# A change to a kernel

A Trainium2 kernel in raw Bass. Each change is traced through the code before it is run; then its result is given, and at the end why.

## The kernel

This version passes the check below. Parts that the changes do not touch are left out, as marked.

~~~python
from contextlib import ExitStack
import concourse.bass as bass
from concourse import mybir
F32 = mybir.dt.float32
I32 = mybir.dt.int32
U32 = mybir.dt.uint32
F16 = mybir.dt.float16
ALU = mybir.AluOpType
ACT = mybir.ActivationFunctionType
AX_X = mybir.AxisListType.X
P = 128
EPS = 1e-5
NODE_BLOCK = 125
RUN = 5
WINDOWS = 25
HOT_WINDOWS = 4
STEPS = 25
FIRST_GROUP = 1
HIDDEN = 15
# ... lines 20 to 22 left out
def kernel_body(nc, x, src, dst, dst_src, w_gnn, b_gnn, U_i, V_i, b_i, U_c, V_c, b_c, U_o, V_o, b_o, out):
    N, D = x.shape
    E = src.shape[0]
    H = U_i.shape[1]
    DH = D // P
    HH = H // P
    CHUNKS = N // STEPS
    NB = NODE_BLOCK
    BLOCKS = N // NB
    GROUPS_S = STEPS // RUN
    ROWS = NB // RUN
    EDGE_ROWS = 125
    EDGE_COLS = E // EDGE_ROWS
    WIN_EDGES = P
    NW = BLOCKS * WINDOWS
    WIN_BATCHES = GROUPS_S
    WIN_ROWS = CHUNKS
# ... lines 40 to 52 left out
    x1_dram = nc.dram_tensor("x1_dram", (N, D), F32, kind="Internal").ap()
    ORDER_S = [(FIRST_GROUP + g) % GROUPS_S for g in range(GROUPS_S)]
    ORDER = [RUN * k + s for s in ORDER_S for k in range(RUN)]
    with ExitStack() as ctx:
# ... lines 57 to 62 left out
        x_sb = sb("x_sb", [NB, BLOCKS, D])
# ... lines 64 to 66 left out
        def early(parts, n, dt=F32):
            a = gx_flat[0:parts, at[0]:at[0] + n]
# ... lines 69 to 75 left out
        before = early(EDGE_ROWS, NW)
# ... lines 77 to 87 left out
        assert at[0] <= 2 * RUN * MT * CHUNKS
        at[0] = 2 * RUN * MT * CHUNKS
# ... lines 90 to 92 left out
        at[0] = 2 * RUN * MT * CHUNKS
# ... lines 94 to 98 left out
        inside = early(P, KEYS_WIDE)
        low_key = early(P, KEYS_WIDE)
        at[0] = max(at[0], after_rows)
        U_sb = early(P, DH * 3 * H).rearrange("p (d n h) -> p d n h", d=DH, n=3)
# ... lines 103 to 109 stand in the diff
        line = h_flat[0:NB, 0:BLOCKS * LINE // 2].bitcast(F16).rearrange("p (j f) -> p j f", f=LINE)
        at[0] = 0
        def general(n, dt=F32):
            at[0] += n
            a = h_flat[0:EDGE_ROWS, at[0] - n:at[0]]
# ... lines 115 to 138 left out
        ident = sb("ident", [P, P])
# ... lines 140 to 163 left out
        TB = 2
# ... lines 165 to 173 left out
        gap = sb("gap", [P, 2, HH, CHUNKS - 1])
# ... lines 175 to 177 left out
        bank = [ps(f"bank{i}", [P, 512]) for i in range(8)]
# ... lines 179 to 185 left out
        ps_out = bank[2:5]
# ... lines 187 to 243 left out
        x1_stored = sem("x1_stored")
        z2_ready = sem("z2_ready")
# ... lines 246 to 278 left out
        c_ready = [sem(f"c_ready{i}") for i in range(2)]
# ... lines 280 to 288 left out
        x1_back = sem("x1_back")
        hT_ready = sem("hT_ready")
        out_ready = sem("out_ready")
        out_done = sem("out_done")
        out_again = sem("out_again")
        DONE = 3 * STEPS - RUN * FIRST_GROUP
        LAST_ROUND = DONE - STEPS
        POST = DONE - HIDDEN
        def slot_of(t):
            return (t - 1 + RUN * FIRST_GROUP) % STEPS
        def ends_round(t):
            return slot_of(t) == STEPS - 1 and t < DONE
        def c_before(t):
            return C_START if slot_of(t) == 0 else slot_of(t) % RUN
        def c_after(t):
            return C_START if ends_round(t) else (slot_of(t) + 1) % RUN
        def h_before(t):
            return h_start[:, :, :] if slot_of(t) == 0 else h_after(t - 1)
# ... lines 307 to 325 stand in the diff
        FINISH_AT, NORM_AT, TURN_AT, HIGH_AT, LOW_AT = (17, 2), (10, 3), (8, 3), (12, 3), (1, 4)
        ROUND = 3.0 * 2.0 ** 22
        BATCHES = [(RUN * g + b, min(RUN * g + b + TB, RUN * (g + 1))) for g in range(GROUPS_S)
                   for b in range(0, RUN, TB)]
# ... lines 330 to 332 left out
        def out_group(w):
            j, i = divmod(w, WINDOWS)
            k = next(k for k, e in enumerate(OUT_ENDS) if i < e)
            return j * len(OUT_ENDS) + k, i - OUT_STARTS[k], i == OUT_ENDS[k] - 1
        def gates_at(j, i):
            return [(b, (j0, j1), u) for b, (j0, j1) in enumerate(BATCHES) for u in range(UNITS)
                    if (j, i) == divmod((j1 + 2) * WINDOWS + 20 + 6 * u, WINDOWS)]
        def early_turn(j, i, at_i, behind=0):
            t = j - behind - 3 - RUN
            return t if i == at_i and 1 <= t <= HIDDEN else 0
        E_SEED, E_PRODUCTS, E_GATE, E_OUT, E_OUT_GATE, E_TANH = 1, 4, 8, 12, 15, 19
        E_CELL, E_STATE = (21, 0), (9, 1)
        def tiles_of(eng, one):
            one(0, 0)
            with eng.Fori(0, (EDGE_COLS - 3) // 2) as i:
                one(i * 2 + 1, 1)
                one(i * 2 + 2, 0)
# ... lines 350 to 358 stand in the diff
                    with eng.Fori(0, CHUNKS) as r:
                        rounds(r * STEPS + POST, r + 1)
                if outputs:
                    outputs()
        block = ctx.enter_context(nc.Block())
# ... lines 364 to 370 stand in the diff
            for c in range(BLOCKS // X_CHUNK):
                js = slice(c * X_CHUNK, (c + 1) * X_CHUNK)
                for r in range(RUN):
                    sp.dma_start(x_sb[parts(r), js, :], x_rows[c, r, :, :, :]).then_inc(x_in[c], 16)
            sp.wait_ge(line_ready, BLOCKS)
# ... lines 376 to 395 stand in the diff
                        sp.dma_start(x_sb[parts(r), RUN * k:RUN * (k + 1), :], x_rows[k, r, :, :, :]).then_inc(g_in, 16)
                sp.dma_start(g_dst, dst.rearrange("(r c) -> r c", c=EDGE_COLS)).then_inc(g_in, 16)
                sp.dma_start(g_src, src.rearrange("(r c) -> r c", c=EDGE_COLS)).then_inc(g_in, 16)
# ... lines 399 to 413 stand in the diff
            n_later = len(later)
            nc.gpsimd.iota(row_thr[:, 0:n_later * CHUNKS], pattern=[[RUN, n_later], [STEPS, CHUNKS]],
                           base=RUN * FIRST_GROUP, channel_multiplier=0,
                           allow_small_or_imprecise_dtypes=True).then_inc(iotas, 1)
            nc.gpsimd.iota(row_thr[:, n_later * CHUNKS:NW], pattern=[[RUN, GROUPS_S - n_later], [STEPS, CHUNKS]],
                           base=0, channel_multiplier=0, allow_small_or_imprecise_dtypes=True).then_inc(iotas, 1)
            nc.gpsimd.iota(col_thr[:, 0:n_later], pattern=[[RUN, n_later]], base=RUN * FIRST_GROUP,
                           channel_multiplier=STEPS, allow_small_or_imprecise_dtypes=True).then_inc(iotas, 1)
            nc.gpsimd.iota(col_thr[:, n_later:GROUPS_S], pattern=[[RUN, GROUPS_S - n_later]], base=0,
                           channel_multiplier=STEPS, allow_small_or_imprecise_dtypes=True).then_inc(iotas, 1)
            nc.gpsimd.memset(ones[:, :], 1.0).then_inc(consts, 1)
            nc.gpsimd.memset(ident[:, :], 0.0).then_inc(ident_zero, 1)
            pool.wait_ge(ident_zero, 1)
            nc.gpsimd.affine_select(out=ident[:, :], in_=ident[:, :], compare_op=ALU.not_equal, fill=1.0, base=0,
# ... lines 428 to 435 left out
            for b in range(WIN_BATCHES):
                pool.indirect_dma_start(
                    win_rows[:, b, :], None, dst.rearrange("(r c) -> r c", c=EDGE_COLS),
                    bass.IndirectOffsetOnAxis(ap=row_i[:, b:b + 1].bitcast(U32), axis=0),
                ).then_inc(win_rows_in[b], 16)
            def weights_top(n, n0, n1):
                pool.wait_ge(w_max_ready, n)
                nc.gpsimd.partition_all_reduce(w_top[:, n0:n1], w_max[:, n0:n1], P, bass.bass_isa.ReduceOp.max
# ... lines 444 to 452 left out
            def root(turn, j):
                y, t, v = rstd[:, j:j + 1], newton[:, j:j + 1], var_eps[:, j:j + 1]
                def link(ins):
                    roots[0] += 1
                    ins.then_inc(root_seq, 1)
                    pool.wait_ge(root_seq, roots[0])
                pool.wait_ge(guess_ready, turn + 1)
                for n in range(3):
# ... lines 461 to 463 left out
                    last = nc.gpsimd.tensor_tensor(y, y, t, ALU.mult)
                    if n < 2:
                        link(last)
                last.then_inc(root_ready, 1)
            def early_old_part(t):
# ... lines 469 to 472 left out
                nc.gpsimd.tensor_tensor(hc_w, h16[:, 0, :, :], c_st[:, c_before(t), :, :], ALU.mult).then_inc(e_hc, 1)
# ... lines 474 to 479 left out
            def low_part(q, h, seen):
# ... lines 481 to 483 left out
                nc.gpsimd.tensor_tensor(h16[:, 1, :, c0:c1], h[:, :, c0:c1], h16[:, 0, :, c0:c1],
                                        ALU.subtract).then_inc(lo_ready[q], 1)
# ... lines 486 to 489 left out
            pool.wait_ge(e_hi, HIDDEN)
            for t in range(HIDDEN + 1, DONE + 1):
                n = t - HIDDEN
                if t <= ROUGH:
# ... lines 494 to 497 left out
                    if t == ROUGH:
                        pool.sem_inc(lo_ready[0], n)
                        pool.sem_inc(lo_ready[1], n)
                        low_part(0, h_after(t), n)
# ... lines 502 to 505 left out
                if t < DONE:
                    low_part(0, h_after(t), n)
            def general_block(j):
# ... lines 509 to 511 left out
                def one(e, b):
# ... lines 513 to 516 left out
                    nc.gpsimd.tensor_copy(g_src_now[:, b:b + 1], g_src[:, bass.ds(e, 1)]).then_inc(g_src_copied, 1)
                    pool.wait_ge(g_src_copied, turn + 1)
                    pool.sem_inc(waits_passed)
                    pool.indirect_dma_start(
                        g_rows[:, b, :], None, h_dram,
                        bass.IndirectOffsetOnAxis(ap=g_src_now[:, b:b + 1].bitcast(U32), axis=0),
# ... lines 523 to 525 left out
            def general_blocks():
                for j in range(BLOCKS):
                    general_block(j)
            def run_round(done, starts):
                pool.wait_ge(start_ready, starts)
                pool.sem_inc(waits_passed)
                def step(seen, before, after, c):
                    old_part(0, before, c)
                    low_part(1, before, seen)
                    old_part(1, before, c)
# ... lines 536 to 547 stand in the diff
            act.dma_start(w_sb[:, 0:DH * D].rearrange("p (d h) -> p d h", d=DH),
                          w_gnn.rearrange("(a p) h -> p a h", p=P)).then_inc(w_in, 16)
            with nc.allow_non_contiguous_dma("bias to every partition"):
                act.dma_start(w_sb[:, DH * D:(DH + 1) * D], b_gnn.partition_broadcast(P)).then_inc(w_in, 16)
# ... lines 552 to 561 left out
            def first_norm(j):
# ... lines 563 to 565 left out
                nc.scalar.activation(z[:, j % 4, :], x_sb[:, j, :], ACT.Identity, bias=shift[:, j:j + 1],
# ... lines 567 to 608 left out
            def early_seed(t, m0, m1):
# ... lines 610 to 618 left out
                nc.scalar.activation(ps_early[:, 0:(m1 - m0) * CHUNKS].rearrange("p (m k) -> p m k", k=CHUNKS),
                                     gx[:, slot_of(t), m0:m1, :], ACT.Copy).then_inc(e_seed, 1)
# ... lines 621 to 625 left out
            def early_tanh(t):
                act.wait_ge(e_c, t)
                nc.scalar.activation(tc_w, c_st[:, c_after(t), :, :], ACT.Tanh, scale=0.5).then_inc(e_tc, 1)
            act.wait_ge(consts, 7)
            for j in range(BLOCKS + LAG):
                for i in range(WINDOWS):
                    w = j * WINDOWS + i
                    if j < BLOCKS and out_group(w)[2]:
                        group, last, _ = out_group(w)
# ... lines 635 to 673 left out
            def seed_ig(q, s):
                c0, c1 = COLS[q]
                n = c1 - c0
                nc.scalar.activation(ps_g[q][:, 0:2 * HH * n].rearrange("p (m k) -> p m k", k=n),
                                     gx[:, bass.ds(s, 1), 0:2 * HH, c0:c1], ACT.Copy).then_inc(ig_seed[q], 1)
            def seed_o(q, s):
                c0, c1 = COLS[q]
                n = c1 - c0
                nc.scalar.activation(ps_x[q][:, 0:HH * n].rearrange("p (m k) -> p m k", k=n),
                                     gx[:, bass.ds(s, 1), 2 * HH:MT, c0:c1], ACT.Copy).then_inc(o_seed[q], 1)
# ... lines 684 to 697 left out
            def cell_tanh(q, turn, c, c0, c1):
                act.wait_ge(c_ready[q], turn)
# ... lines 700 to 737 left out
            def general_blocks():
# ... lines 739 to 773 left out
        def _(pe):
            pe.wait_ge(consts, 7)
            pe.wait_ge(before_ready, 1)
            for b in range(WIN_BATCHES):
                mm = nc.tensor.matmul(bank[7][0:WIN_ROWS, b:b + 1], before[:, b * WIN_ROWS:(b + 1) * WIN_ROWS],
                                      ones[0:EDGE_ROWS, 0:1], start=True, stop=True)
            mm.then_inc(before_ps, 1)
            for j in range(BLOCKS + 2):
                if j < BLOCKS:
# ... lines 783 to 785 left out
                    for d in range(DH):
                        mm = nc.tensor.transpose(bank[5 + j % 2][:, d * NB:(d + 1) * NB],
                                                 z[:, j % 4, d * P:(d + 1) * P], ident[0:NB, 0:NB])
                    mm.then_inc(zT_ps, 1)
                if j >= 2:
# ... lines 791 to 798 left out
                    parts = [(d, w_part, z_part) for w_part, z_part in PRODUCTS for d in range(DH)]
                    for n, (d, w_part, z_part) in enumerate(parts):
                        mm = nc.tensor.matmul(bank[t % 2][0:NB, 0:D], zT[:, t % 3, z_part, d, :],
                                              W16[:, w_part, d, :], start=False, stop=(n == len(parts) - 1))
                    mm.then_inc(line_ps, 1)
            pe.wait_ge(edges_f, 1)
            for a in range(2):
                for b in range(WIN_BATCHES):
                    mm = nc.tensor.transpose(edges_at(a, b), win_edges_f[:, a, b, :], ident[0:WIN_ROWS, 0:WIN_ROWS])
            mm.then_inc(edges_ps, 1)
# ... lines 809 to 813 left out
            def turn_z2(t):
                pe.wait_ge(z2_ready, t + 1)
                if t >= 1:
                    pe.wait_ge(z2T_ready, t)
                for d in range(DH):
                    mm = nc.tensor.transpose(ps_zT[:, d * NB:(d + 1) * NB], z2[:, t % 2, d * P:(d + 1) * P],
                                             ident[0:NB, 0:NB])
                mm.then_inc(z2T_ps, 1)
            tile = 0
            def gates_x(n_blocks, buf, turned):
# ... lines 824 to 829 left out
                parts = [(d, w_part, z_part) for w_part, z_part in PRODUCTS for d in range(DH)]
                for half in range(2):
                    m = tile % MT
                    for n, (d, w_part, z_part) in enumerate(parts):
                        mm = nc.tensor.matmul(ps_gates[:, half * TB * NB:half * TB * NB + n_blocks * NB],
# ... lines 835 to 838 left out
                mm.then_inc(gx_ps, 1)
            def early_products(t, m0, m1):
# ... lines 841 to 846 left out
                for m in range(m0, m1):
                    for d in range(HH):
                        mm = nc.tensor.matmul(ps_early[:, (m - m0) * CHUNKS:(m - m0 + 1) * CHUNKS],
                                              V16[:, 0, d, m * P:(m + 1) * P], h16[:, 0, d, :], start=False,
                                              stop=(d == HH - 1), skip_group_check=True)
                mm.then_inc(e_ps, 1)
            pe.wait_ge(keys_ready, 1)
            pe.wait_ge(line_ready, BLOCKS)
            for j in range(BLOCKS + LAG):
                for i in range(WINDOWS):
# ... lines 857 to 867 left out
                    if (j, i) == (RUN + 3, WINDOWS - 1):
                        pe.wait_ge(uv_split, 6)
                        nc.tensor.matmul(ps_early[:, 0:2 * HH * CHUNKS], V16[:, 0, 0, 0:P],
                                         V16[:, 0, 0, 0:2 * HH * CHUNKS], start=True, stop=True).then_inc(bits_early, 1)
# ... lines 872 to 880 left out
                    if 0 <= t < BLOCKS:
# ... lines 882 to 885 left out
                        mm = sums(t, s)
                        if s == BLOCKS - 1:
                            mm.then_inc(sum_ps, 1)
# ... lines 889 to 894 left out
            pe.wait_ge(e_gate, 2 * HIDDEN)
            pe.wait_ge(x1_ready, BLOCKS)
            for q, (c0, c1) in enumerate(COLS):
                for to, m in ((ps_g[q], 2 * HH), (ps_x[q], HH)):
                    mm = nc.tensor.matmul(to[:, 0:m * (c1 - c0)], V16[:, 0, 0, 0:P], V16[:, 0, 0, 0:m * (c1 - c0)],
                                          start=True, stop=True)
            mm.then_inc(bits_set, 1)
            def multiply(q, m0, m1, to, part, last):
# ... lines 903 to 905 left out
                for m in range(m0, m1):
                    for d in range(HH):
                        mm = nc.tensor.matmul(
                            to[:, (m - m0) * n:(m - m0 + 1) * n], V16[:, v_part, d, m * P:(m + 1) * P],
                            h16[:, h_part, d, c0:c1], start=False,
                            stop=(last and d == HH - 1), skip_group_check=True)
                return mm
# ... lines 913 to 919 left out
            def full_products(q, turn, hi_seen, lo_seen):
# ... lines 921 to 924 left out
                pe.wait_ge(o_seed[q], turn)
                for part in PRODUCTS[:2]:
                    multiply(q, 2 * HH, MT, ps_x[q], part, False)
                pe.wait_ge(lo_ready[q], lo_seen)
# ... lines 929 to 947 stand in the diff
                    if t <= ROUGH:
# ... lines 949 to 956 stand in the diff
                turn_block = BLOCKS + j
                bank_sum = ps_sum[turn_block % 2]
                pe.wait_ge(x1_ready, turn_block - 1)
                run = j // G_RUN * G_RUN
                def one(e, b):
# ... lines 962 to 968 left out
                    first, last = (isinstance(e, int) and e == v for v in (0, EDGE_COLS - 1))
                    nc.tensor.matmul(bank_sum[:, 0:D + 1], g_hot[:, b, :], g_rows[:, b, D:2 * D + 1],
                                     start=first, stop=False, skip_group_check=True)
                    nc.tensor.matmul(bank_sum[:, 0:D], g_hot[:, b, :], g_rows[:, b, 0:D],
                                     start=False, stop=last, skip_group_check=True).then_inc(g_used, 1)
# ... lines 974 to 981 left out
            def general_blocks():
                for j in range(BLOCKS):
                    general_block(j)
                for q, (c0, c1) in enumerate(COLS):
                    for to, m in ((ps_g[q], 2 * HH), (ps_x[q], HH)):
                        mm = nc.tensor.matmul(to[:, 0:m * (c1 - c0)], V16[:, 0, 0, 0:P],
                                              V16[:, 0, 0, 0:m * (c1 - c0)], start=True, stop=True)
                mm.then_inc(bits_set, 1)
            def run_round(done, starts):
                def step(seen, turn):
                    full_products(0, turn, seen, seen)
                    full_products(1, turn, seen, turn)
                for r in range(RUN):
                    step(done + (starts + r), done + (1 + r))
                with pe.Fori(1, GROUPS_S) as s:
# ... lines 997 to 1004 stand in the diff
            seq = [0]
            def flat(w):
                return w[:, :, :, :].rearrange("p d n h -> p (d n h)")
            linked = [dve_seq]
            def counted_op(ins):
                ins.then_inc(linked[0], 1)
                seq[0] += 1
            def settle():
                dve.wait_ge(linked[0], seq[0])
            def link(ins):
                counted_op(ins)
                settle()
            def to_root(j0, j1):
                return nc.vector.tensor_scalar(var_eps[:, j0:j1], mv[:, j0:j1, 1], EPS, None, ALU.add)
            sqrts = [0]
            def rounded(t):
                link(nc.vector.tensor_scalar(t, t, ROUND, None, ALU.add))
                link(nc.vector.tensor_scalar(t, t, ROUND, None, ALU.subtract))
            def floor_of(to, t, n):
                link(nc.vector.tensor_scalar(to, t, 1.0 / n, -(n - 1) / (2.0 * n), ALU.mult, ALU.add))
                rounded(to)
            def places(node, win, chunk, part):
                floor_of(win, node, RUN)
                floor_of(chunk, win, RUN)
                floor_of(part, chunk, ROWS)
                for to, by, of in ((node, -float(RUN), win), (win, -float(RUN), chunk), (chunk, -float(ROWS), part),
                                   (win, float(RUN), part)):
                    link(nc.vector.scalar_tensor_tensor(out=to, in0=of, scalar=by, in1=to, op0=ALU.mult, op1=ALU.add))
# ... lines 1033 to 1040 left out
            def chunk_stats(j):
                if j % X_CHUNK == 0:
                    dve.wait_ge(x_in[j // X_CHUNK], 16 * RUN)
                nc.vector.bn_stats(stats[:, j, :], x_sb[:, j, :]).then_inc(stats_ready, 1)
# ... lines 1045 to 1074 left out
            def scales(n0, n1, top, times):
# ... lines 1076 to 1078 left out
                nc.vector.tensor_scalar(w_unscale[:, n0:n1].bitcast(I32), w_exp[:, n0:n1], -float(top << 23), None,
                                        ALU.add).then_inc(unscales_ready, 1)
                nc.vector.tensor_scalar(w_scale[:, n0:n1].bitcast(I32), w_exp[:, n0:n1], -1.0,
                                        float((127 + 127 + top) << 23), ALU.mult, ALU.add).then_inc(scales_ready, 1)
# ... lines 1083 to 1096 left out
            def split_bias():
# ... lines 1098 to 1102 left out
                nc.vector.scalar_tensor_tensor(out=b16[:, :], in0=b_parts[:, 1, :], scalar=ident[0:2, 1:2],
                                               in1=b_parts[:, 0, :], op0=ALU.mult, op1=ALU.add).then_inc(b_split, 1)
# ... lines 1105 to 1131 left out
            for c in range(BLOCKS // X_CHUNK):
                for j in range(c * X_CHUNK, (c + 1) * X_CHUNK + (4 if (c + 1) * X_CHUNK == BLOCKS else 0)):
# ... lines 1134 to 1136 left out
                    if j == 1:
                        dve.wait_ge(w_hi, 1)
                        dve.wait_ge(consts, 7)
                        nc.vector.scalar_tensor_tensor(out=W16[:, 1, :, :],
                                                       in0=w_sb[:, 0:DH * D].rearrange("p (d h) -> p d h", d=DH),
                                                       scalar=w_scale[:, 0:1], in1=W16[:, 0, :, :], op0=ALU.mult,
                                                       op1=ALU.subtract).then_inc(w_split, 1)
                        split_bias()
                        window_starts()
                    if j >= 2 and j - 2 < BLOCKS:
                        t = j - 2
                        dve.wait_ge(zT_hi, t + 1)
                        nc.vector.tensor_tensor(zT[:, t % 3, 1, :, :],
                                                bank[5 + t % 2][:, 0:DH * NB].rearrange("p (d n) -> p d n", d=DH),
                                                zT[:, t % 3, 0, :, :], ALU.subtract).then_inc(zT_ready, 1)
                    if j >= 4:
                        t = j - 4
                        dve.wait_ge(line_hi, t + 1)
                        nc.vector.tensor_tensor(line[:, t, 0:D], bank[t % 2][0:NB, 0:D], line[:, t, D:2 * D],
                                                ALU.subtract).then_inc(line_ready, 1)
# ... lines 1157 to 1166 left out
            cols = [slice(0, n_first), slice(n_first, NW)]
# ... lines 1168 to 1187 left out
            def finish(j, turn):
# ... lines 1189 to 1195 left out
                nc.vector.scalar_tensor_tensor(out=x_sb[:, j, :], in0=ps_sum[turn % 2][0:NB, 0:D], scalar=inv[:, 0:1],
                                               in1=x_sb[:, j, :], op0=ALU.mult, op1=ALU.add).then_inc(x1_ready, 1)
# ... lines 1198 to 1201 left out
                nc.vector.tensor_scalar(rstd[:, j:j + 1].bitcast(I32), var_eps[:, j:j + 1].bitcast(I32), -0.5,
                                        float(RSQRT_GUESS), ALU.mult, ALU.add).then_inc(guess_ready, 1)
            def second_norm(j, turn):
# ... lines 1205 to 1207 left out
                nc.vector.tensor_scalar(z2[:, turn % 2, :], x_sb[:, j, :], mv[:, j, 0:1], rstd[:, j:j + 1],
                                        ALU.subtract, ALU.mult).then_inc(z2_ready, 1)
            def second_low(turn, buf, pos):
                dve.wait_ge(z2T_hi, turn + 1)
                nc.vector.tensor_tensor(z2T[:, buf, 1, :, pos, :],
                                        ps_zT[:, 0:DH * NB].rearrange("p (d n) -> p d n", d=DH),
                                        z2T[:, buf, 0, :, pos, :], ALU.subtract).then_inc(z2T_ready, 1)
            def count_covered():
# ... lines 1216 to 1221 left out
                nc.vector.tensor_reduce(covered[:, :], inside, AX_X, ALU.add).then_inc(covered_ready, 1)
# ... lines 1223 to 1239 left out
            def early_cell(t):
# ... lines 1241 to 1246 left out
                nc.vector.scalar_tensor_tensor(out=c_st[:, c_after(t), :, :], in0=hc_w, scalar=0.5, in1=ig_w,
                                               op0=ALU.mult, op1=ALU.add).then_inc(e_c, 1)
            def early_state(t):
                dve.wait_ge(e_tc, t)
                nc.vector.scalar_tensor_tensor(out=h16[:, 0, :, :], in0=gate_w[:, 2 * HH:MT, :], scalar=1.0, in1=tc_w,
                                               op0=ALU.add, op1=ALU.mult).then_inc(e_hi, 1)
            for j in range(BLOCKS + LAG):
                for i in range(WINDOWS):
# ... lines 1255 to 1270 left out
                    if j in (3, 4, 5) and i in (4, 12, 20) and 0 <= (j - 4) * 3 + (4, 12, 20).index(i) + 1 < 6:
# ... lines 1272 to 1274 left out
                        nc.vector.scalar_tensor_tensor(out=w16[:, 1, :, m * H:(m + 1) * H], in0=w_from[:, :, m, :],
                                                       scalar=w_scale[:, 1 + u:2 + u],
                                                       in1=w16[:, 0, :, m * H:(m + 1) * H], op0=ALU.mult,
                                                       op1=ALU.subtract).then_inc(uv_split, 1)
                    if (j, i) == (RUN + 3, 0):
                        nc.vector.memset(c_st[:, :, :, :], 0.0).then_inc(e_start, 1)
# ... lines 1281 to 1298 left out
            def cell(q, turn, c, c0, c1):
                dve.wait_ge(ig_ready[q], turn)
                nc.vector.scalar_tensor_tensor(out=c_st[:, c, :, c0:c1], in0=hc[:, q, :, 0:c1 - c0], scalar=0.5,
                                               in1=ig[:, q, :, 0:c1 - c0], op0=ALU.mult, op1=ALU.add
                                               ).then_inc(c_ready[q], 1)
# ... lines 1304 to 1306 left out
            def seed_o(q, t):
                c0, c1 = COLS[q]
                n = c1 - c0
                if t > HIDDEN + 1:
                    dve.wait_ge(o_gate[q], t - 1 - HIDDEN)
                nc.vector.tensor_copy(ps_x[q][:, 0:HH * n].rearrange("p (m k) -> p m k", k=n),
                                      gx[:, slice(slot_of(t), slot_of(t) + 1), 2 * HH:MT, c0:c1]).then_inc(o_seed[q], 1)
            def state_next(q, t):
                c0, c1 = cols_after(t, q)
                n = c1 - c0
                h = h_after(t)
                dve.wait_ge(tc_ready[q], t - HIDDEN)
                full_next = t >= ROUGH
                by = ROUGH - HIDDEN if t == ROUGH else 1
# ... lines 1321 to 1325 left out
                dve.wait_ge(o_ps[q], t - HIDDEN)
# ... lines 1327 to 1337 left out
                elif full_next:
                    state(1, h[:, :, c0:c1], n).then_inc(h_ready[1], by)
            edges_set = [0]
            def counted_edge(ins):
# ... lines 1342 to 1353 stand in the diff
            dve.wait_ge(bits_set, 1)
            for q in range(2):
                seed_o(q, HIDDEN + 1)
            for t in range(HIDDEN + 1, DONE + 1):
                n = t - HIDDEN
                def cell_after(q):
                    cell(q, n, c_after(t), *cols_after(t, q))
                if t <= ROUGH:
                    for q in range(2):
                        new_part(q, n)
                        cell_after(q)
                    for q in range(2):
# ... lines 1366 to 1385 stand in the diff
                                    ).then_inc(near_ready, 1)
            dve.wait_ge(near_ps, 1)
            link(nc.vector.tensor_scalar(far_f[:, :], ps_one[0:1, 0:1], float(P * 2 * HH * (CHUNKS - 1)), None,
                                         ALU.is_lt))
            link(nc.vector.tensor_tensor(far_f[:, :], far_f[:, :], open_f[:, :], ALU.max))
            nc.vector.tensor_copy(far_i[:, :], far_f[:, :]).then_inc(far_ready, 1)
            def general_block(j):
                link(nc.vector.tensor_scalar(g_rel, g_key, -float(j * P), None, ALU.add))
                def one(e, b):
# ... lines 1395 to 1398 left out
                    nc.vector.tensor_scalar(g_hot[:, b, :], iota[0:EDGE_ROWS, :, 0], g_rel[:, bass.ds(e, 1)], None,
# ... lines 1400 to 1406 left out
            def general_blocks():
# ... lines 1408 to 1410 left out
                for of, row_length in ((g_src, NB), (g_dst, P)):
                    link(nc.vector.tensor_copy(g_rel, of))
                    places(g_rel, g_win, g_chunk, g_part)
                    link(nc.vector.scalar_tensor_tensor(out=g_key, in0=g_chunk, scalar=float(RUN), in1=g_rel,
                                                        op0=ALU.mult, op1=ALU.add))
                    link(nc.vector.scalar_tensor_tensor(out=g_key, in0=g_win, scalar=float(row_length), in1=g_key,
                                                        op0=ALU.mult, op1=ALU.add))
                    if of is g_src:
                        nc.vector.tensor_copy(g_src, g_key).then_inc(g_rows_ready, 1)
# ... lines 1420 to 1426 stand in the diff
            def run_round(done, starts):
# ... lines 1428 to 1434 stand in the diff
                nc.vector.tensor_copy(c_st[:, C_START, :, 1:CHUNKS], c_st[:, STEPS % RUN, :, 0:CHUNKS - 1]
                                      ).then_inc(start_ready, 1)
                for q, (c0, c1) in enumerate(COLS):
                    dve.wait_ge(h_ready[q], done + starts)
                    nc.vector.tensor_scalar(h16[:, 0, :, c0:c1], h_start[:, :, c0:c1], 1.0, None, ALU.mult
# ... lines 1440 to 1442 left out
                def step(q, turn, h, c):
                    c0, c1 = COLS[q]
                    new_part(q, turn)
                    cell(q, turn, c, c0, c1)
                    dve.wait_ge(tc_ready[q], turn)
                    state(q, h16[:, 0, :, c0:c1], c1 - c0).then_inc(hi_ready[q], 1)
# ... lines 1449 to 1465 stand in the diff
def kernel(**inputs):
    import numpy as _np
    import concourse.bacc as _bacc
# ... lines 1469 to 1485 left out
~~~

## The check

Each version is built for the chip and then run in the instruction-level simulator with its race detector on. The run must end, and the outputs must be finite and agree with the reference within bounds. A version can fail by a data race, a semaphore race, a deadlock, NaN or inf, wrong values, a read of memory that it has not written, or a refusal by the build. The simulator fills memory that was never written with NaN and refuses most reads of bytes that still belong to an earlier tile.

## Change 1, to the kernel above

~~~diff
--- before.py
+++ after.py
@@ -103,7 +103,7 @@
         V_sb = early(P, HH * 3 * H).rearrange("p (d n h) -> p d n h", d=HH, n=3)
         assert at[0] <= STEPS * MT * CHUNKS
         h_flat = sb("h_flat", [P, BLOCKS * LINE // 2])
-        h_states = h_flat[:, 0:STEPS * H // P * CHUNKS].rearrange("p (s m k r) -> p s m k r", s=GROUPS_S, m=HH, r=RUN)
+        h_states = h_flat[:, 0:STEPS * HH * CHUNKS].rearrange("p (t m k) -> p t m k", t=STEPS, m=HH)
         h_start = sb("h_start", [P, HH, CHUNKS])
         C_START = RUN
         c_st = sb("c_st", [P, RUN + 1, HH, CHUNKS])
@@ -307,19 +307,19 @@
         def h_after(t):
             if ends_round(t):
                 return h_start[:, :, :]
-            return h_states[:, slot_of(t) // RUN, :, :, slot_of(t) % RUN]
+            return h_states[:, slot_of(t), :, :]
         def cols_after(t, q):
             c0, c1 = COLS[q]
             return (c0 + 1, min(c1 + 1, CHUNKS)) if ends_round(t) else (c0, c1)
-        def h_step(s, r):
-            return h_states[:, bass.ds(s, 1), :, :, r].rearrange("p s m k -> p (s m) k")
-        def out_at(t):
-            g, k = divmod(t - LAST_ROUND - RUN - 1, RUN)
-            blocks = [RUN * k + g] if t > LAST_ROUND + RUN and t <= DONE else []
-            if t == DONE:
-                blocks += [RUN * k + GROUPS_S - 1 for k in range(RUN)]
-            return blocks
-        OUT_ORDER = [RUN * k + s for s in range(GROUPS_S) for k in range(RUN)]
+        def h_step(t):
+            return h_states[:, bass.ds(t, 1), :, :].rearrange("p t m k -> p (t m) k")
+        def out_parts(t, q):
+            step = t - LAST_ROUND - (2 if q == 1 else 3)
+            parts = [(step, 1 - q)] if step >= 0 else []
+            if (t, q) == (DONE, 1):
+                parts += [(STEPS - 2, 1), (STEPS - 1, 0), (STEPS - 1, 1)]
+            return parts
+        OUT_ALL = [(step, d) for step in range(STEPS) for d in range(HH)]
         PRODUCTS = [(0, 0), (1, 0), (0, 1)]
         LAG = 4
         SUM_AFTER = WINDOWS + 3
@@ -350,9 +350,11 @@
             one(EDGE_COLS - 2, 1)
             one(EDGE_COLS - 1, 0)
         uv_parts = [(n, u, w, w16) for u, (w, w16) in enumerate(((U_sb, U16), (V_sb, V16))) for n in range(3)]
-        def where_far(eng, general_blocks, rounds, outputs):
+        def where_far(eng, general_blocks, rounds, outputs, first=None):
             eng.wait_ge(far_ready, 1)
             with eng.If(eng.value_load(far_i[0:1, 0:1], min_val=0, max_val=1) > 0):
+                if first:
+                    first()
                 with eng.If(eng.value_load(open_i[0:1, 0:1], min_val=0, max_val=1) > 0):
                     general_blocks()
                 if rounds:
@@ -364,7 +366,8 @@
         @block.sync
         def _(sp):
             x_rows = x.rearrange("(k i s r) d -> k r i s d", k=RUN, i=ROWS, r=RUN)
-            out_rows = out.rearrange("(k i s r) d -> s r i k d", k=RUN, i=ROWS, r=RUN)
+            x1_rows = x1_dram.rearrange("(k i s r) d -> s r i k d", k=RUN, i=ROWS, r=RUN)
+            out_steps = out.rearrange("(c t) d -> c t d", t=STEPS)
             def parts(r):
                 return slice(r, NB, RUN)
             sp.dma_start(dst_rows, dst.rearrange("(r c) -> r c", c=EDGE_COLS)).then_inc(dst_rows_in, 16)
@@ -376,20 +379,24 @@
             sp.dma_start(h_dram.rearrange("(j p) f -> p j f", p=NB), line).then_inc(line_stored, 16)
             def store_x1(g):
                 s = ORDER_S[g]
-                sp.dma_start(x1_dram.rearrange("(p j) d -> p j d", p=NB)[:, s::RUN, :], x_sb[:, s::RUN, :]
-                             ).then_inc(x1_stored, 16)
+                for r in range(RUN):
+                    sp.dma_start(x1_rows[s, r, :, :, :], x_sb[parts(r), s::RUN, :]).then_inc(x1_stored, 16)
+            def load_x1():
+                sp.dma_start(x_sb[:, :, :], x1_dram.rearrange("(c t) d -> c t d", t=STEPS)).then_inc(x1_back, 16)
             for g in range(GROUPS_S):
                 sp.wait_ge(x1_ready, RUN * (g + 1))
                 store_x1(g)
-            def store_out(s, k0, k1, done):
-                for r in range(RUN):
-                    sp.dma_start(out_rows[s, r, :, k0:k1, :], x_sb[parts(r), RUN * k0 + s:RUN * (k1 - 1) + s + 1:RUN, :]
-                                 ).then_inc(done, 16)
-            pieces = [(s, 0, RUN) for s in range(GROUPS_S - 1)] + [(GROUPS_S - 1, 0, 3), (GROUPS_S - 1, 3, RUN)]
-            for s, k0, k1 in pieces:
-                sp.wait_ge(out_ready, RUN * s + k1)
-                store_out(s, k0, k1, out_done)
-            sp.wait_ge(out_done, 16 * RUN * len(pieces))
+            sp.wait_ge(x1_stored, 16 * BLOCKS)
+            sp.wait_ge(z2_ready, BLOCKS)
+            load_x1()
+            def store_out(t0, t1, done):
+                sp.dma_start(out_steps[:, t0:t1, :], x_sb[:, t0:t1, :]).then_inc(done, 16)
+            pieces = [(0, 5), (5, 10), (10, 15), (15, 20), (20, 23), (23, 24), (24, 25)]
+            for t0, t1 in pieces:
+                sp.wait_ge(out_ready, HH * t1)
+                store_out(t0, t1, out_done)
+            def all_out():
+                sp.wait_ge(out_done, 16 * len(pieces))
             def general_blocks():
                 for k in range(RUN):
                     for r in range(RUN):
@@ -399,15 +406,16 @@
                 sp.wait_ge(x1_ready, 2 * BLOCKS)
                 for g in range(GROUPS_S):
                     store_x1(g)
-                sp.wait_ge(x1_stored, 2 * 16 * GROUPS_S)
+                sp.wait_ge(x1_stored, 2 * 16 * BLOCKS)
                 sp.wait_ge(gx_ready, MT * (len(BATCHES) + BLOCKS))
             def outputs():
-                sp.dma_start(x_sb[:, :, :], x1_dram.rearrange("(p j) d -> p j d", p=NB)).then_inc(x1_back, 16)
+                load_x1()
                 for s in range(GROUPS_S):
-                    sp.wait_ge(out_ready, BLOCKS + RUN * (s + 1))
-                    store_out(s, 0, RUN, out_again)
-                sp.wait_ge(out_again, 16 * RUN * GROUPS_S)
-            where_far(sp, general_blocks, None, outputs)
+                    sp.wait_ge(out_ready, HH * (STEPS + RUN * (s + 1)))
+                    store_out(RUN * s, RUN * (s + 1), out_again)
+                sp.wait_ge(out_again, 16 * GROUPS_S)
+            where_far(sp, general_blocks, None, outputs, all_out)
+            all_out()
         @block.gpsimd
         def _(pool):
             later = list(range(FIRST_GROUP, GROUPS_S))
@@ -536,12 +544,11 @@
                     low_part(0, after, seen + 1)
                 low_part(0, h_start[:, :, :], done + starts)
                 for r in range(RUN):
-                    step(done + (starts + r), h_states[:, 0, :, :, r - 1] if r else h_start[:, :, :],
-                         h_states[:, 0, :, :, r], r if r else C_START)
+                    step(done + (starts + r), h_states[:, r - 1, :, :] if r else h_start[:, :, :],
+                         h_states[:, r, :, :], r if r else C_START)
                 with pool.Fori(1, GROUPS_S) as s:
                     for r in range(RUN):
-                        step(s * RUN + (done + (starts + r)), h_step(s, r - 1) if r else h_step(s - 1, RUN - 1),
-                             h_step(s, r), r)
+                        step(s * RUN + (done + (starts + r)), h_step(s * RUN + (r - 1)), h_step(s * RUN + r), r)
             where_far(pool, general_blocks, run_round, None)
         @block.scalar
         def _(act):
@@ -929,19 +936,15 @@
                 multiply(q, 0, 2 * HH, ps_g[q], PRODUCTS[2], True).then_inc(ig_ps[q], 1)
                 multiply(q, 2 * HH, MT, ps_x[q], PRODUCTS[2], True).then_inc(o_ps[q], 1)
             outs = [0]
-            def turn_out(j, states):
-                s, k = j % RUN, j // RUN
+            def turn_out(step, d, states):
                 n = outs[0]
                 outs[0] += 1
                 for q in range(2):
                     pe.wait_ge(h_ready[q], states)
-                if n >= len(ps_out):
-                    pe.wait_ge(out_ready, n - len(ps_out) + 1)
-                for d in range(HH):
-                    mm = nc.tensor.transpose(
-                        ps_out[n % len(ps_out)][0:NB, d * P:(d + 1) * P],
-                        h_states[:, s, d, ROWS * k:ROWS * (k + 1), :].rearrange("p i r -> p (i r)"), ident[:, :])
-                mm.then_inc(hT_ready, 1)
+                if d == 0 and n >= HH * len(ps_out):
+                    pe.wait_ge(out_ready, n - HH * (len(ps_out) - 1))
+                nc.tensor.transpose(ps_out[n // HH % len(ps_out)][0:CHUNKS, d * P:(d + 1) * P],
+                                    h_states[:, step, d, :], ident[:, :]).then_inc(hT_ready, 1)
             for t in range(HIDDEN + 1, DONE + 1):
                 n = t - HIDDEN
                 for q in range(2):
@@ -949,8 +952,8 @@
                         rough_products(q, n)
                     else:
                         full_products(q, n, n - 1, n)
-                for j in out_at(t):
-                    turn_out(j, LAST_ROUND + RUN * (j % RUN + 1) - HIDDEN)
+                    for step, d in out_parts(t, q):
+                        turn_out(step, d, LAST_ROUND + step + 1 - HIDDEN)
             pe.wait_ge(near_ready, 1)
             nc.tensor.matmul(ps_one[0:1, 0:1], near[:, :], ones[:, 0:1], start=True, stop=True).then_inc(near_ps, 1)
             def general_block(j):
@@ -997,8 +1000,8 @@
                     for r in range(RUN):
                         step(s * RUN + (done + (starts + r)), s * RUN + (done + (1 + r)))
             def outputs():
-                for j in OUT_ORDER:
-                    turn_out(j, POST + CHUNKS * (STEPS + 1))
+                for step, d in OUT_ALL:
+                    turn_out(step, d, POST + CHUNKS * (STEPS + 1))
             where_far(pe, general_blocks, run_round, outputs)
         @block.vector
         def _(dve):
@@ -1342,12 +1345,14 @@
                 ins.then_inc(edge_set, 1)
                 edges_set[0] += 1
             outs = [0]
-            def add_out(j):
+            def add_out(step, d):
                 n = outs[0]
                 outs[0] += 1
                 dve.wait_ge(hT_ready, n + 1)
-                nc.vector.scalar_tensor_tensor(out=x_sb[:, j, :], in0=ps_out[n % len(ps_out)][0:NB, 0:H], scalar=0.5,
-                                               in1=x_sb[:, j, :], op0=ALU.mult, op1=ALU.add).then_inc(out_ready, 1)
+                cols = slice(d * P, (d + 1) * P)
+                nc.vector.scalar_tensor_tensor(out=x_sb[:, step, cols], in0=ps_out[n // HH % len(ps_out)][0:CHUNKS, cols],
+                                               scalar=0.5, in1=x_sb[:, step, cols], op0=ALU.mult, op1=ALU.add
+                                               ).then_inc(out_ready, 1)
             dve.wait_ge(line_stored, 16)
             dve.wait_ge(sum_ps, BLOCKS)
             link(nc.vector.memset(h_start[:, :, 0:1], 0.0))
@@ -1366,20 +1371,27 @@
                         state_next(q, t)
                         seed_o(q, t + 1)
                     continue
+                if t == LAST_ROUND + 2:
+                    dve.wait_ge(x1_back, 16)
                 for q in range(2):
                     new_part(q, n)
                     cell_after(q)
+                    if t < DONE:
+                        for step, d in out_parts(t, q):
+                            add_out(step, d)
+                    elif q == 1:
+                        for half in range(2):
+                            dve.wait_ge(c_ready[half], n)
+                        counted_op(nc.vector.tensor_tensor(gap[:, 1, :, :], c_st[:, c_after(DONE), :, 0:CHUNKS - 1],
+                                                           c_st[:, C_START, :, 1:CHUNKS], ALU.subtract))
                     state_next(q, t)
-                if t == LAST_ROUND + RUN:
-                    dve.wait_ge(x1_stored, 16 * GROUPS_S)
-                for j in out_at(t):
-                    add_out(j)
+            for q in range(2):
+                for step, d in out_parts(DONE, q):
+                    add_out(step, d)
             for q in range(2):
                 dve.wait_ge(h_ready[q], POST)
-            counted_op(nc.vector.tensor_tensor(gap[:, 0, :, :], h_after(DONE)[:, :, 0:CHUNKS - 1],
-                                               h_start[:, :, 1:CHUNKS], ALU.subtract))
-            link(nc.vector.tensor_tensor(gap[:, 1, :, :], c_st[:, c_after(DONE), :, 0:CHUNKS - 1],
-                                         c_st[:, C_START, :, 1:CHUNKS], ALU.subtract))
+            link(nc.vector.tensor_tensor(gap[:, 0, :, :], h_after(DONE)[:, :, 0:CHUNKS - 1],
+                                         h_start[:, :, 1:CHUNKS], ALU.subtract))
             link(nc.vector.tensor_tensor(gap[:, :, :, :], gap[:, :, :, :], gap[:, :, :, :], ALU.mult))
             link(nc.vector.tensor_scalar(gap[:, :, :, :], gap[:, :, :, :], STATE_TOL ** 2, None, ALU.is_le))
             nc.vector.tensor_reduce(near[:, :], gap[:, :, :, :].rearrange("p a m k -> p (a m k)"), AX_X, ALU.add
@@ -1420,7 +1432,7 @@
                         dve.wait_ge(g_rows_ready, 1)
                 for j in range(BLOCKS):
                     general_block(j)
-                nc.vector.memset(h_states[:, GROUPS_S - 1, :, :, RUN - 1], 0.0).then_inc(starts_zero, 1)
+                nc.vector.memset(h_states[:, STEPS - 1, :, :], 0.0).then_inc(starts_zero, 1)
                 nc.vector.memset(c_st[:, :, :, :], 0.0).then_inc(starts_zero, 1)
                 dve.wait_ge(starts_zero, 2)
                 linked[0], seq[0] = dve_seq, chain
@@ -1428,7 +1440,7 @@
                 for q in range(2):
                     dve.wait_ge(h_ready[q], done + starts - 1)
                 dve.wait_ge(lo_ready[0], done + starts - 1)
-                last = h_states[:, GROUPS_S - 1, :, :, RUN - 1]
+                last = h_states[:, STEPS - 1, :, :]
                 for q, (c0, c1) in enumerate(COLS):
                     k0 = max(c0, 1)
                     nc.vector.tensor_copy(h_start[:, :, k0:c1], last[:, :, k0 - 1:c1 - 1]).then_inc(h_ready[q], 1)
@@ -1449,17 +1461,17 @@
                     state(q, h[:, :, c0:c1], c1 - c0).then_inc(h_ready[q], 1)
                 for r in range(RUN):
                     for q in range(2):
-                        step(q, done + (1 + r), h_states[:, 0, :, :, r], (r + 1) % RUN)
+                        step(q, done + (1 + r), h_states[:, r, :, :], (r + 1) % RUN)
                 with dve.Fori(1, GROUPS_S) as s:
                     for r in range(RUN):
                         for q in range(2):
-                            step(q, s * RUN + (done + (1 + r)), h_step(s, r), (r + 1) % RUN)
+                            step(q, s * RUN + (done + (1 + r)), h_step(s * RUN + r), (r + 1) % RUN)
             def outputs():
                 for q in range(2):
                     dve.wait_ge(h_ready[q], POST + CHUNKS * (STEPS + 1))
-                dve.wait_ge(x1_back, 16)
-                for j in OUT_ORDER:
-                    add_out(j)
+                dve.wait_ge(x1_back, 32)
+                for step, d in OUT_ALL:
+                    add_out(step, d)
             where_far(dve, general_blocks, run_round, outputs)
 _INS = ['x', 'src', 'dst', 'L0_gnn_weight', 'L0_gnn_bias', 'L0_ffn_U_i', 'L0_ffn_V_i', 'L0_ffn_b_i',
         'L0_ffn_U_c', 'L0_ffn_V_c', 'L0_ffn_b_c', 'L0_ffn_U_o', 'L0_ffn_V_o', 'L0_ffn_b_o']
~~~

### Trace

1. Hunks in order.
- `h_states` becomes `[P, STEPS, HH, CHUNKS]` over the same `h_flat`.
- `h_after` and `h_step` index by step. `out_at` becomes `out_parts`, yielding (step, half) pairs; `OUT_ALL` replaces `OUT_ORDER`.
- `where_far` gains `first`.
- SP: `x1_rows`, `out_steps`, 25 stores on `x1_stored`, an early `load_x1` on `x1_back`, seven output pieces on `out_done`, and `all_out`.
- SP general branch: new totals for `x1_stored` and `out_again`.
- Pool: indices of `run_round`.
- PE: `turn_out` does one transpose per half, each with `hT_ready`, into `ps_out = bank[2:5]`.
- DVE: `add_out` takes one half; adds move between `cell_after` and `state_next`; the `x1_back` wait and the `gap` order change; the last state's index changes.

2. Sizes. `ORDER` lists 25 blocks of 125, so N = 3125 and CHUNKS = 125. The schedule of `out_parts` fits HH = 2 (the drawn shapes are left out). DONE = 70, LAST_ROUND = 45, POST = 55. `h_states` holds 25·2·125 floats, the same span as before. `h_after(46)` gives slot 0, and t = 70 gives slot 24. `h_step(s * RUN + (r - 1))` runs from 4 (s=1, r=0) to 23 and `h_step(s * RUN + r)` from 5 to 24; all are in bounds.

3. Are rows sent to the right nodes? Partition 5i+r, block 5k+s holds node 625k+25i+5s+r. `x1_rows[s, r]` is [i, k, d], and its source `x_sb[parts(r), s::RUN, :]` is [25, 5, D] in the same order. The reload makes partition c, column t node 25c+t. State k is chunk c at step t, so the transpose `[P, 125] -> [125, 128]` lands on matching partitions, and `out_steps` is the same view. The layout agrees.

4. Can the reload overwrite live `x_sb` or read early DRAM? `sp.wait_ge(x1_stored, 16 * BLOCKS)` needs 400, the full total of 25 DMAs, so every store has landed; the Trainium skill's DMA page makes only the full count a completion. `z2_ready` at 25 follows every `second_norm` read. DVE waits `x1_back` 16 at t=47 before its first add. This closes.

5. General branch. `all_out` runs first, at 7·16 on `out_done`, so `x_sb` has been read before reuse. After it, `x1_stored` needs 800, the second reload takes `x1_back` to 32, and `out_ready` runs from 50 to 100: `HH * (STEPS + 5)` = 60 at first, 100 at last. `out_again` reaches 80. The counts agree.

6. Are PE and DVE in the same output order? t=47: q=1 gives (0,0). t=48: q=0 gives (0,1), q=1 gives (1,0). Midway, t=58: (10,1), (11,0). t=70: (22,1), then (23,0), (23,1), (24,0), (24,1). That is 50 pairs, n = 2·step + d, and DVE takes the same sequence. The value of ROUGH is left out; the schedule supposes the rough turns end before these adds.

7. Deadlock? At t, DVE waits for `hT_ready` before `state_next(q, t)`. PE sends (t-48, 1) after `full_products(0, n)`, needing state from t-2, and (t-47, 0) after `full_products(1, n)`, needing state from t-1. `state_next` itself waits `tc_ready[q]`, which ACT raises only after its own wait for `o_ps[q]`, so those products were needed anyway. At t=70 PE's (24,0) needs `out_ready` ≥ 48−4 = 44, and the loop has produced 45 by t=69. No cycle appears.

8. Does bank reuse across steps close? For (3,0), n=6 and PE waits `out_ready` ≥ 2, which covers both halves of step 0 in bank 2. For (24,0), 44 covers steps 0..21. This closes by `if d == 0 and n >= HH * len(ps_out)`.

9. Within one step, is half 1's write ordered after DVE's read of half 0? Both use `ps_out[n // HH % len(ps_out)]`: one bank, partitions 0..124, columns 0:128 and 128:256. The bytes are disjoint, but the Trainium skill's PSUM page says a PE write and a VectorE read of one bank × quadrant collide even at disjoint columns, and tells authors to guard by bank.
The wait on `out_ready` is skipped for d=1. Formerly both transposes preceded a single `hT_ready` increment; now (step,0) increments at once and lets DVE read.

10. Does another chain order them? Take t=58. DVE's read of (11,0) follows `cell_after(1)` at t=58. PE's write of (11,1) is at t=59, q=0, after `full_products(0, 44)`. Its printed waits are `o_seed[0]`, `lo_ready[0]` and, by its parameters, states of half 0; DVE's `state_next(0, 58)` precedes the read of (11,0). `turn_out(11, 1)` waits `h_ready` ≥ 42, from t=57. No printed wait follows the read; lines 921 to 924 and the ACT order are left out.

11. The end needs no unseen products. PE at t=70 issues (24,0) and (24,1) in succession. Both wait the same `h_ready` ≥ 55, and only (24,0) waits on `out_ready`. DVE's add of (24,0) waits `hT_ready` 49; the (24,1) transpose raises it to 50. Nothing orders that read of bank 2 with that write to bank 2. DVE is likely busy with (22,1), (23,0) and (23,1) while PE writes, so they may not meet in time, but the order is not enforced. `OUT_ALL` has the same shape for all 25 steps where that branch runs.

12. The `gap` move. At t=70, q=1, DVE waits both `c_ready` at 55, then reads `c_st` slot `c_after(70)` = 0 and `C_START`. The op is counted, and the later `link` settles it before the square. Operands are one SBUF pair on DVE, legal. `add_out` has one PSUM and one SBUF tensor input, also legal.

13. Weighing. Addresses, counts, layout and liveness agree. The weakness is the shared bank of a step's two halves: PE's second transpose and DVE's read of the first have no order, certain in the code though the bytes differ and the timing is mostly wide. If the detector judges by bank, it is a PSUM conflict, and the first fault met; if it judges by bytes or by actual overlap, the version may pass. The forecast is a data race on `ps_out`, with moderate confidence.

Verdict before the run: it fails with a data race (chance of passing: 45 in 100).

### Result

The version failed with a data race.

~~~text
PsumBankConflict: PSUM bank conflict (core 0): PE WRITE(bank2) and the earlier DVE READ(bank2) both use PSUM bank 2, partitions 0-31, and nothing orders them: the earlier instruction is DVE instruction #933 and engine PE is only synchronized with DVE instructions through #930.
Prior Instruction I-19435 : DVE TensorScalarPtr wait:S[hT_ready]>=1 out=[dt.float32@x_sb_set:[[6400, 125], [1, 128]]] in=[dt.float32@bank2_set:[[512, 125], [1, 128]], 0.5, dt.float32@x_sb_set:[[6400, 125], [1, 128]]] op0=AluOpType.mult reverse0=False op1=AluOpType.add reverse1=False apply_transpose=False is_tensor_scalar_addr=False is_scalar_tensor_tensor=True is_tensor_tensor_scan=False negate_second_output=False  update:S[out_ready]++1
Current Instruction I-12117 :  PE Matmult wait:S[h_ready1]>=31 out=[dt.float32@bank2_set+128:[[512, 125], [1, 128]]] in=[dt.float32@ident_set:[[128, 128], [1, 128]], dt.float32@h_flat_set+125:[[6425, 128], [1, 125]]] start_tensor_calc=True stop_tensor_calc=True is_transpose=True tile_size=(128, 128) tile_position=(0, 0)  update:S[hT_ready]++1
~~~

## Trying a fix

Steps 9 and 10 found this fault. PE's write waits `h_ready1` ≥ 31, state 0, and its `bank2_set+128` is half (0,1); DVE #933, waiting `hT_ready` ≥ 1, reads (0,0). PE is synchronized only through #930. A repair must order or separate the halves' bank uses.

~~~diff
--- before.py
+++ after.py
@@ -942,7 +942,7 @@
                 for q in range(2):
                     pe.wait_ge(h_ready[q], states)
-                if d == 0 and n >= HH * len(ps_out):
-                    pe.wait_ge(out_ready, n - HH * (len(ps_out) - 1))
-                nc.tensor.transpose(ps_out[n // HH % len(ps_out)][0:CHUNKS, d * P:(d + 1) * P],
+                if n >= len(ps_out):
+                    pe.wait_ge(out_ready, n - len(ps_out) + 1)
+                nc.tensor.transpose(ps_out[n % len(ps_out)][0:CHUNKS, d * P:(d + 1) * P],
                                     h_states[:, step, d, :], ident[:, :]).then_inc(hT_ready, 1)
             for t in range(HIDDEN + 1, DONE + 1):
@@ -1351,5 +1351,5 @@
                 dve.wait_ge(hT_ready, n + 1)
                 cols = slice(d * P, (d + 1) * P)
-                nc.vector.scalar_tensor_tensor(out=x_sb[:, step, cols], in0=ps_out[n // HH % len(ps_out)][0:CHUNKS, cols],
+                nc.vector.scalar_tensor_tensor(out=x_sb[:, step, cols], in0=ps_out[n % len(ps_out)][0:CHUNKS, cols],
                                                scalar=0.5, in1=x_sb[:, step, cols], op0=ALU.mult, op1=ALU.add
                                                ).then_inc(out_ready, 1)
~~~

Each half now takes the next of three banks, and half n waits `out_ready` ≥ n−2, the read of half n−3, its bank's last use. At t=70, half 48 needs 46 and DVE can add half 45 without it, so no cycle appears. The `OUT_ALL` pass continues from n=50 with the same rule. The tighter waits, the left-out earlier users of banks 2 to 4 and a fault hidden behind this stop are the remaining risks; a pass is likely. Chance of passing: 86 in 100.

The patched version passed the check.

The run confirms the bank rotation and that its waits end; it was not made on a chip. The patch cures the fault: consecutive halves use different banks, and bank reuse waits for the read of half n − 3. It gives up run-ahead: half 48 waits for 46 adds instead of 44. Transpose and add stay split per half. `OUT_ALL` goes through the same two functions, so it needs no separate mend.

## Why change 1 failed

The deciding rule is in the message: same bank, same partitions, no order. The Trainium skill's PSUM page agrees that a PE write and a VectorE read collide even at disjoint columns.

Before the change, one increment after both transposes kept DVE out until the whole bank was written, and the `out_ready` wait kept PE out until the bank's previous read was done.

By that page, if the accesses met on a chip, the read would mostly return wrong data with `PSUM_COLLISION`. Whether they would meet in time is not run.

The trace in hindsight. The forecast of a data race on `ps_out` was right. Steps 9 to 11 hold and decided it. The message names the earliest pair, where the trace worked t=58 and the end; the cause is the same. Recounts agree: (0,0) at t=47, (0,1) at t=48, 45 adds by t=69, 48 − 4 = 44.

Step 10 left `full_products` lines 921 to 924 open; the message shows that they add no order that reaches this read. Step 13's doubt whether the detector goes by bank is settled: the columns are disjoint and it still objects. "timing is mostly wide" was a guess, not run. Step 2's assumed HH = 2 fits the half offset 128 and the 256-column rows of `x_sb`.

The patched version passed with a bank per half and a wait for each reuse, which agrees with this reading.

To carry over. When one semaphore increment per group of PE writes is split into one per piece, check that pieces sharing a PSUM bank and quadrant cannot be read while a later piece is written, even at disjoint columns. Either some chain of waits must order each such read and write (one increment after the last piece does, and so does a producer's wait before the later piece), or the pieces that may overlap in time need different banks or quadrants, with each reuse ordered after the last read.
